# A change to a kernel

A Trainium2 kernel in raw Bass. Each change is traced through the code before it is run; then its result is given, and at the end why.

## The inputs

From the reference program:

~~~python
kernel_name = 'mk_metaformer_d1_conv_nchw512_42a2f5'
~~~

The reference program's inputs, by name, type and shape:

~~~text
x: float32 [16, 512, 32, 32]
L0_conv_w_qkv: float32 [1536, 512]
L0_conv_w_proj: float32 [512, 512]
L0_conv_b_proj: float32 [512]
L0_ffn_fc1_w: float32 [2048, 512]
L0_ffn_fc1_b: float32 [2048]
L0_ffn_fc2_w: float32 [256, 2048]
L0_ffn_fc2_b: float32 [256]
~~~

## The kernel

This version passes the check below. Parts that the changes do not touch are left out, as marked.

~~~python
from contextlib import ExitStack
import concourse.bass as bass
from concourse import mybir
F32 = mybir.dt.float32
F32R = mybir.dt.float32r
F16 = mybir.dt.float16
I32 = mybir.dt.int32
ALU = mybir.AluOpType
ACT = mybir.ActivationFunctionType
AX = mybir.AxisListType
RMAX = bass.bass_isa.ReduceOp.max
P = 128
B = 16
C = 512
J = C // P
N = 1024
H = N // 2
HD = 64
HEADS = C // HD
PAIRS = HEADS // 2
CHUNKS = N // P
HID = 2048
G = HID // P
M2 = C // 2
MT = M2 // P
T2 = N // 2
LN_C_EPS = 1e-6
LN_T_EPS = 1e-5
# ... lines 29 to 38 stand in the diff
    def at(self, b, n):
        return (b + (1 if self.primed else 0)) * self.per + n
def wait(eng, count, b, n):
    eng.wait_ge(count.sem, count.at(b, n))
class Norm:
    def __init__(self, nc, ctx, tag, eps, bank, ones):
        def sb(name, shape, dt=F32):
            return ctx.enter_context(nc.sbuf_tensor(f"{name}_{tag}", shape, dt))
# ... lines 47 to 59 stand in the diff
        self.centred = cnt("centred", 2)
        self.squared = cnt("squared", 2)
# ... lines 62 to 72 stand in the diff
            wait(pool, self.x_summed, b, h)
        elif not (isinstance(b, int) and b == 0):
            wait(pool, self.sq_summed, b - 1, 2)
        self.nc.gpsimd.tensor_tensor(self.pair_sum[:, :, :], x[:, 0:2, t], x[:, 2:4, t],
                                     ALU.add).then_inc(self.x_pair.sem, 1)
# ... lines 78 to 94 stand in the diff
        wait(act, self.centred, b, h + 1)
# ... lines 96 to 98 left out
    def pool_sq_sum(self, pool, b, h):
# ... lines 100 to 104 left out
        self.nc.gpsimd.tensor_tensor(self.pair_sum[:, :, :], self.sq[:, 0:2, :], self.sq[:, 2:4, :],
                                     ALU.add).then_inc(self.sq_pair.sem, 1)
        wait(pool, self.sq_pair, b, h + 1)
        self.nc.gpsimd.tensor_tensor(self.sq_sum[:, h, :], self.pair_sum[:, 0, :], self.pair_sum[:, 1, :],
# ... lines 109 to 139 stand in the diff
    nc.tensor.matmul(out, a_hi, b_lo, start=False, stop=False, skip_group_check=skip)
    return nc.tensor.matmul(out, a_lo, b_hi, start=False, stop=stop, skip_group_check=skip)
def attention(nc, x_dram, wqkv_dram, wproj_dram, bproj_dram, x1_dram):
    ctx = ExitStack()
    with ctx:
        def sb(name, shape, dt=F32):
            return ctx.enter_context(nc.sbuf_tensor(name, shape, dt))
        def sem(name):
            return ctx.enter_context(nc.semaphore(name))
        def cnt(name, per, primed=False):
            return Count(sem(name), per, primed)
# ... lines 151 to 161 left out
        e_tmp = sb("e_tmp", [P, 2, N])
        ek_hi = sb("ek_hi", [P, PAIRS, N], F32R)
        ek_lo = sb("ek_lo", [P, PAIRS, N], F32R)
# ... lines 165 to 170 left out
        qv_hi = sb("qv_hi", [P, PAIRS, P], F32R)
        qv_lo = sb("qv_lo", [P, PAIRS, P], F32R)
        mt_hi = sb("mt_hi", [P, PAIRS, C], F32R)
        mt_lo = sb("mt_lo", [P, PAIRS, C], F32R)
# ... lines 175 to 181 stand in the diff
        k_bias = sb("k_bias", [P, PAIRS])
        k_sum = sb("k_sum", [P, PAIRS])
        k_inv = sb("k_inv", [P, PAIRS])
        k_gain = sb("k_gain", [P, PAIRS])
        q_max = sb("q_max", [P, 2, HEADS])
        q_sum = sb("q_sum", [P, 2, HEADS])
# ... lines 188 to 196 stand in the diff
        w_ready = sem("w_ready")
        consts = sem("consts")
        xl = cnt("x_loaded", 16)
        x1_stored = cnt("x1_stored", 32)
        xs = cnt("x_scaled", 2)
        xhi = cnt("xn_hi_ready", 2)
        xlo = cnt("xn_lo_ready", 2)
        k_full = cnt("k_full", PAIRS)
        k_maxed = cnt("k_maxed", PAIRS)
# ... lines 206 to 212 stand in the diff
        q_shift = cnt("q_shifted", CHUNKS)
# ... lines 214 to 220 left out
        vn_lo_r = cnt("vn_lo_ready", CHUNKS, True)
# ... lines 222 to 229 stand in the diff
        o_full = cnt("o_full", J, True)
        x1_r = cnt("x1_ready", J, True)
        block = ctx.enter_context(nc.Block())
# ... lines 233 to 239 left out
        def _(sp):
# ... lines 241 to 248 left out
            def body(b, par, last):
                for half in range(2):
                    j = slice(2 * half, 2 * half + 2)
# ... lines 252 to 254 left out
                if not last:
                    sp.dma_start(xb[:, par, :, :], x_dram[b + 2]).then_inc(xl.sem, 16)
            batches(sp, body)
# ... lines 258 to 267 stand in the diff
            def norm_sums(b, par):
# ... lines 269 to 271 left out
            def xn_low(b, h):
                t = slice(h * H, h * H + H)
                wait(pool, xhi, b, h + 1)
                nc.gpsimd.tensor_tensor(xn_lo[:, :, t], xc[:, :, t], xn_hi[:, :, t],
                                        ALU.subtract).then_inc(xlo.sem, 1)
            def k_low(b, j):
                wait(pool, ek_hi_r, b, j + 1)
                nc.gpsimd.tensor_tensor(ek_lo[:, j, :], e_tmp[:, j % 2, :], ek_hi[:, j, :].bitcast(F32),
                                        ALU.subtract).then_inc(ek_lo_r.sem, 1)
            def v_low(b, t):
                wait(pool, vn_hi_r, b, t + 1)
                nc.gpsimd.tensor_tensor(vn_lo[:, t % 2, :], vn[:, t % 2, :], vn_hi[:, t % 2, :],
                                        ALU.subtract).then_inc(vn_lo_r.sem, 1)
# ... lines 285 to 289 left out
            def body(b, par, last):
                more = not (last and par)
                k_low(b, 0)
                k_low(b, 1)
                if more:
                    norm_sums(b + 1, 1 - par)
                for t in range(1, CHUNKS):
                    v_low(b, t - 1)
                    if more and t in (4, 5):
# ... lines 299 to 311 stand in the diff
                                 scale=w_scale).then_inc(wq_hi_done, 1)
            nc.scalar.activation(wp_hi[:, :, :], wp_st.rearrange("p (j n) -> p j n", j=PAIRS),
                                 ACT.Copy).then_inc(wq_hi_done, 1)
            def xn_high(b, h, free):
                t = slice(h * H, h * H + H)
                wait(act, xs, b, h + 1)
                if free is not None:
                    wait(act, k_full, free, PAIRS)
# ... lines 320 to 332 stand in the diff
            def q_high(b, t):
# ... lines 334 to 343 left out
            def v_high(b, t):
                wait(act, v_norm, b, t + 1)
                nc.scalar.activation(vn_hi[:, t % 2, :], vn[:, t % 2, :], ACT.Copy).then_inc(vn_hi_r.sem, 1)
            for h in range(2):
                norm.act_square(act, xc, 0, h)
            for h in range(2):
                norm.act_guess(act, 0, h)
            for h in range(2):
# ... lines 352 to 359 stand in the diff
                    q_high(b, t)
                    if t:
                        v_high(b, t - 1)
                    if more and t in (3, 4):
# ... lines 364 to 378 stand in the diff
                    for h in range(2):
# ... lines 380 to 382 left out
        def _(dve):
# ... lines 384 to 391 left out
            nc.vector.tensor_scalar(un_scale.bitcast(I32), exp_bits.bitcast(I32), 1.0, float(-24 * 2 ** 23),
                                    ALU.mult, ALU.add)
            nc.vector.tensor_scalar(m_scale.bitcast(I32), exp_bits.bitcast(I32), 1.0, float(-20 * 2 ** 23),
                                    ALU.mult, ALU.add)
            nc.vector.tensor_scalar(w_scale.bitcast(I32), exp_bits.bitcast(I32), -1.0, float(268 * 2 ** 23),
# ... lines 397 to 402 stand in the diff
                                           wq_hi[:, :, :].rearrange("p j n -> p (j n)"), ALU.mult,
                                           ALU.subtract).then_inc(w_ready, 2)
            dve.wait_ge(wq_hi_done, 2)
# ... lines 406 to 411 stand in the diff
                wait(dve, norm.squared, b, h + 1)
                nc.vector.scalar_tensor_tensor(
                    xc[:, :, t], xc[:, :, t], -0.5 * X_SCALE,
                    norm.m2r[:, :].unsqueeze(1).broadcast_to((P, J, H)), ALU.mult, ALU.mult).then_inc(xs.sem, 1)
# ... lines 416 to 420 left out
            def k_tile(b, j, s):
                wait(dve, k_full, b, j + 1)
                nc.vector.reduce_max(k_max[:, j:j + 1], ring[s % 3][:, :, :].rearrange("p a n -> p (a n)"),
                                     AX.X).then_inc(k_maxed.sem, 1)
                wait(dve, k_maxed, b, j + 1)
                nc.vector.tensor_scalar(k_bias[:, j:j + 1], k_max[:, j:j + 1], un_scale, -1.0, ALU.mult,
                                        ALU.mult).then_inc(k_biased.sem, 1)
# ... lines 428 to 431 left out
            def q_shift_chunk(b, t):
                bank = ring[(t + 2) % 3][:, 0, :]
                wait(dve, q_full, b, t + 1)
                nc.vector.reduce_max(q_max[:, t % 2, :], heads(bank), AX.X).then_inc(q_maxed.sem, 1)
                wait(dve, q_maxed, b, t + 1)
                if t >= 2:
                    wait(dve, eq_hi_r, b, t - 1)
                nc.vector.tensor_tensor(heads(eq[:, t % 2, :]), heads(bank), spread(q_max[:, t % 2, :]),
                                        ALU.subtract).then_inc(q_shift.sem, 1)
            def v_chunk(b, t):
                bank = ring[(t + 2) % 3][:, 1, :]
# ... lines 443 to 445 left out
                nc.vector.reciprocal(q_inv[:, t % 2, :], q_sum[:, t % 2, :]).then_inc(q_inved.sem, 1)
# ... lines 447 to 452 left out
                nc.vector.scalar_tensor_tensor(heads(vn[:, t % 2, :]), heads(bank), V_SCALE,
                                               spread(q_inv[:, t % 2, :]), ALU.mult,
                                               ALU.mult).then_inc(v_norm.sem, 1)
            def q_low(b, t):
                wait(dve, eq_hi_r, b, t + 1)
                nc.vector.scalar_tensor_tensor(eq_lo[:, t % 2, :], eq[:, t % 2, :], E_SCALE,
                                               eq_hi[:, t % 2, :], ALU.mult,
                                               ALU.subtract).then_inc(eq_lo_r.sem, 1)
# ... lines 461 to 467 stand in the diff
                k_tile(b, 0, 0)
                k_tile(b, 1, 1)
                for t in range(CHUNKS):
                    if more and t in (3, 4):
# ... lines 472 to 484 stand in the diff
                for d in range(2):
                    s = slice(d * HD, d * HD + HD)
# ... lines 487 to 500 stand in the diff
                                                   ALU.mult, ALU.subtract).then_inc(mt_lo_r.sem, 1)
                for j in range(J):
                    wait(dve, o_full, b, j + 1)
                    nc.vector.scalar_tensor_tensor(
                        xb[:, par, j, :], ring[(14 + j) % 3][:, :, :].rearrange("p a n -> p (a n)"),
                        bproj[:, j:j + 1], xb[:, par, j, :], ALU.add, ALU.add).then_inc(x1_r.sem, 1)
            batches(dve, body)
        @block.tensor
        def _(pe):
            pe.sem_inc(o_full.sem, J)
            pe.sem_inc(qv_used.sem, CHUNKS)
            pe.wait_ge(consts, 4)
            pe.wait_ge(w_ready, 4)
            def k_half(b, j, s, h):
                t = slice(h * H, h * H + H)
                w = slice(C + j * P, C + j * P + P)
                for c in range(J):
                    last = split3(nc, ring[s % 3][:, h, :], wq_hi[:, c, w], wq_lo[:, c, w], xn_hi[:, c, t],
                                  xn_lo[:, c, t], c == 0, c == J - 1)
                return last
            def chunk(b, t):
                ts = slice(t * P, t * P + P)
                for part, count in ((0, q_full), (1, v_full)):
                    w = slice(part * 2 * C, part * 2 * C + C)
                    for c in range(J):
                        last = split3(nc, ring[(t + 2) % 3][:, part, :], xn_hi[:, c, ts], xn_lo[:, c, ts],
                                      wq_hi[:, c, w], wq_lo[:, c, w], c == 0, c == J - 1)
                    last.then_inc(count.sem, 1)
            def qv_chunk(b, t):
# ... lines 530 to 534 left out
                for p in range(PAIRS):
                    s = slice(p * P, p * P + P)
                    last = split3(nc, qv_bank[:, p, :], eq_hi[:, i, s], eq_lo[:, i, s], vn_hi[:, i, s],
# ... lines 538 to 556 stand in the diff
                k.then_inc(k_full.sem, 1)
# ... lines 558 to 561 left out
                for t in range(CHUNKS):
                    if t == 0:
                        wait(pe, x1_r, b - 1, 4)
                    elif t < 3:
                        wait(pe, k_exp, b, t)
                    else:
                        wait(pe, v_norm, b, t - 2)
                    chunk(b, t)
# ... lines 570 to 576 stand in the diff
                for h in range(2):
# ... lines 578 to 585 left out
                for p in range(PAIRS):
                    if p == 0:
                        wait(pe, v_norm, b, 8)
                    if p == 2:
                        wait(pe, k_exp, b, 3)
                    split3(nc, ring[(12 + p // 2) % 3][:, p % 2, :], qv_hi[:, p, :], qv_lo[:, p, :],
                           wp_hi[:, p, :], wp_lo[:, p, :], True, True).then_inc(m_full.sem, 1)
                for j in range(J):
                    if j == 0:
                        wait(pe, k_exp, b, 4)
                    elif j == 3:
                        wait(pe, x1_r, b, 1)
                    js = slice(j * P, j * P + P)
# ... lines 599 to 605 stand in the diff
                                          ek_hi[:, p, t], ek_lo[:, p, t], p == 0, p == PAIRS - 1)
                    last.then_inc(o_full.sem, 1)
            batches(pe, body)
def feed_forward(nc, x1_dram, fc1t_dram, fc1b_dram, interp_dram, fc2t_dram, fc2b_dram, out_dram):
    ctx = ExitStack()
    with ctx:
        def sb(name, shape, dt=F32):
            return ctx.enter_context(nc.sbuf_tensor(name, shape, dt))
        def sem(name):
            return ctx.enter_context(nc.semaphore(name))
# ... lines 616 to 621 stand in the diff
        w2_lo = sb("w2_lo", [P, G, M2], F32R)
        xb = sb("fx", [P, J, N])
        zb = sb("zb", [P, 2, J, N])
# ... lines 625 to 631 stand in the diff
        gain = sb("gain", [P, N])
        pairc = sb("pairc", [P, MT, H])
        quad = sb("quad", [P, 2, MT, T2])
        ll_hi = sb("ll_hi", [P, MT, T2], F32R)
        ll_lo = sb("ll_lo", [P, MT, T2], F32R)
        ht = sb("ht", [P, 2, T2])
        h_hi = sb("h_hi", [P, 4, T2], F32R)
        h_lo = sb("h_lo", [P, 4, T2], F32R)
# ... lines 640 to 650 stand in the diff
        w1_hi_r = sem("w1_hi_ready")
        w1_lo_r = sem("w1_lo_ready")
# ... lines 653 to 655 left out
        meaned = cnt("mean_kept", 2)
        paired = cnt("channel_pairs", 2)
        pair_normed = cnt("pairs_normed", 2)
# ... lines 659 to 665 stand in the diff
        h_hi_r = cnt("h_hi_ready", G)
        h_lo_r = cnt("h_lo_ready", G, True)
        h_used = cnt("h_used", G, True)
        changed = cnt("change_raw", MT)
        halved = cnt("change_ready", MT)
        added = cnt("add_ready", MT)
# ... lines 672 to 683 left out
        def _(sp):
            sp.dma_start(w1_st, fc1t_dram).then_inc(w_in, 16)
            sp.dma_start(interp[:, :, :], interp_dram).then_inc(w_in, 16)
# ... lines 687 to 696 left out
            def body(b, par, last, first):
# ... lines 698 to 702 left out
                if last and par:
# ... lines 704 to 706 left out
            batches(sp, body)
# ... lines 708 to 714 stand in the diff
                    norm.pool_sum(pool, xb, b, h)
            def pair(b, par, h):
                t = slice(h * H, h * H + H)
                wait(pool, norm.centred, b, h + 1)
                if h:
                    wait(pool, quaded, b, h)
# ... lines 721 to 727 stand in the diff
                                        ALU.mult).then_inc(scaled.sem, 1)
# ... lines 729 to 735 left out
            pool.wait_ge(w1_full, MT * 4)
# ... lines 737 to 742 left out
        def _(act):
            act.wait_ge(consts, 2)
            act.wait_ge(w_in, 80)
            nc.scalar.activation(w2_hi[:, :, :], w2_st, ACT.Copy).then_inc(w2_hi_r, 1)
# ... lines 747 to 757 stand in the diff
                    wait(act, h_full, free, G)
                nc.scalar.activation(ll_hi[:, :, :], quad[:, par, :, :], ACT.Copy,
                                     scale=-0.25).then_inc(ll_hi_r.sem, 1)
            def hidden(b, g):
                wait(act, h_full, b, g + 1)
                if g >= 2:
# ... lines 764 to 770 stand in the diff
                    wait(act, h_used, b, g - 3)
                else:
                    wait(act, h_used, b - 1, G + g - 3)
                nc.scalar.activation(h_hi[:, g % 4, :], ht[:, g % 2, :], ACT.Copy).then_inc(h_hi_r.sem, 1)
# ... lines 775 to 782 stand in the diff
                for g in range(G):
                    if more and g in MEAN_AT:
# ... lines 785 to 792 stand in the diff
            batches(act, body)
        @block.vector
        def _(dve):
            dve.sem_inc(h_lo_r.sem, G)
            dve.wait_ge(w2_hi_r, 1)
            nc.vector.tensor_tensor(w2_lo[:, :, :], w2_st, w2_hi[:, :, :].bitcast(F32),
                                    ALU.subtract).then_inc(w2_lo_r, 1)
# ... lines 800 to 806 stand in the diff
                if h == 0:
# ... lines 808 to 827 stand in the diff
                nc.vector.scalar_tensor_tensor(ll_lo[:, :, :], quad[:, par, :, :], -0.25,
                                               ll_hi[:, :, :].bitcast(F32), ALU.mult,
                                               ALU.subtract).then_inc(ll_lo_r.sem, 1)
            def hidden_low(b, g):
# ... lines 832 to 847 stand in the diff
                    nc.vector.tensor_tensor(add[:, m, :].rearrange("p (t s) -> p t s", s=2),
                                            change[:, m, :].unsqueeze(2).broadcast_to((P, T2, 2)),
                                            mean[:, par, :].rearrange("p (t s) -> p t s", s=2),
                                            ALU.add).then_inc(added.sem, 1)
            def result(b, par, j):
                wait(dve, added, b, j // 2 + 1)
                wait(dve, scaled, b, j + 1)
                nc.vector.tensor_tensor(zb[:, par, j, :], zb[:, par, j, :], add[:, j // 2, :],
# ... lines 856 to 880 stand in the diff
            batches(dve, body)
        @block.tensor
        def _(pe):
            pe.sem_inc(h_used.sem, G)
            pe.wait_ge(w_in, 80)
# ... lines 886 to 922 stand in the diff
                more = not (last and par)
# ... lines 924 to 939 stand in the diff
    attention(nc, x.rearrange(by_batch, j=J), wqkv_t, wproj_t, bproj, scratch.rearrange(by_batch, j=J))
    feed_forward(nc, scratch.rearrange(by_batch, j=J), fc1_t, fc1_b, interp, fc2_t, fc2_b,
                 out.rearrange(by_batch, j=J))
def kernel(**inputs):
# ... lines 944 to 950 left out
    interp = np.zeros((C, M2), np.float32)
    interp[np.arange(C), at] = np.float32(1.0) - frac
# ... lines 953 to 964 left out
        "interp": tiles(by_tile(interp, MT)),
# ... lines 966 to 975 left out
~~~

## The check

Each version is built for the chip and then run in the instruction-level simulator with its race detector on. The run must end, and the outputs must be finite and agree with the reference within bounds. A version can fail by a data race, a semaphore race, a deadlock, NaN or inf, wrong values, a read of memory that it has not written, or a refusal by the build. The simulator fills memory that was never written with NaN and refuses most reads of bytes that still belong to an earlier tile. The race detector takes semaphore waits and drains, with what follows from them, as order. Queue order serves between TensorE's matmuls and transposes, except in the row-tile case below; on another engine it does not order a compute instruction's write after an earlier compute instruction's read, whatever the distance. It also counts as data races, when nothing orders them, two engines on one PSUM bank and 32-partition quadrant, reads included; two matmuls from different row tiles of one tiling mode into one bank and quadrant; and two Pool instructions in which different Q7 cores both read or both write the same 16 partitions, the cores being counted from each operand's start partition. A wait on an engine's compute instruction covers its earlier compute instructions. Most reads of SBUF or PSUM bytes last written under another tensor's name are refused, padding included.

## Change 1, to the kernel above

~~~diff
--- before.py
+++ after.py
@@ -29,10 +29,12 @@
 X_SCALE = 1024.0
 E_SCALE = 32768.0
 V_SCALE = 2.0 ** -19
-MEAN_PE = (4, 6)
-VAR_PE = (8, 11)
-MEAN_AT = (4, 6)
-VAR_AT = (8, 11)
+MEAN_PE = (6, 7)
+VAR_PE = (10, 11)
+MEAN_AT = (6, 7)
+GUESS_AT = 11
+NEWTON_AT = 11
+BAND_AT = (12, 13)
 class Count:
     def __init__(self, sem, per, primed=False):
         self.sem, self.per, self.primed = sem, per, primed
@@ -47,13 +49,15 @@
         def cnt(name, per):
             return Count(ctx.enter_context(nc.semaphore(f"{name}_{tag}")), per)
         self.nc, self.eps, self.bank, self.ones = nc, eps, bank, ones
+        self.banks = bank.shape[1]
+        self.units = 2 // self.banks
         self.pair_sum = sb("pair_sum", [P, 2, H])
         self.x_sum = sb("x_sum", [P, 2, H])
         self.sq = sb("sq", [P, J, H])
         self.sq_sum = sb("sq_sum", [P, 2, H])
-        self.r0 = sb("r0", [P, H])
-        self.step = sb("step", [P, H])
-        self.m2r = sb("m2r", [P, H])
+        self.eps_col = sb("eps_col", [P, 1])
+        self.r0 = sb("r0", [P, self.banks * H])
+        self.m2r = sb("m2r", [P, self.banks * H])
         self.x_pair = cnt("x_pair", 2)
         self.x_summed = cnt("x_summed", 2)
         self.mean = cnt("mean", 2)
@@ -62,11 +66,15 @@
         self.sq_pair = cnt("sq_pair", 2)
         self.sq_summed = cnt("sq_summed", 2)
         self.var = cnt("var", 2)
-        self.logged = cnt("logged", 2)
-        self.guessed = cnt("guessed", 2)
-        self.guess_sq = cnt("guess_sq", 2)
-        self.guess_err = cnt("guess_err", 2)
-        self.inv_dev = cnt("inv_dev", 2)
+        self.logged = cnt("logged", self.units)
+        self.guessed = cnt("guessed", self.units)
+        self.guess_sq = cnt("guess_sq", self.units)
+        self.guess_err = cnt("guess_err", self.units)
+        self.inv_dev = cnt("inv_dev", self.units)
+    def half_bank(self, h):
+        return self.bank[:, h % self.banks, :]
+    def unit_bank(self):
+        return self.bank[:, :, :].rearrange("p a n -> p (a n)")
     def pool_sum(self, pool, x, b, h):
         t = slice(h * H, h * H + H)
         if h:
@@ -78,17 +86,19 @@
         wait(pool, self.x_pair, b, h + 1)
         self.nc.gpsimd.tensor_tensor(self.x_sum[:, h, :], self.pair_sum[:, 0, :], self.pair_sum[:, 1, :],
                                      ALU.add).then_inc(self.x_summed.sem, 1)
-    def pe_mean(self, pe, b, h, bank_free=None):
+    def pe_mean(self, pe, b, h):
         wait(pe, self.x_summed, b, h + 1)
-        if bank_free is not None:
-            bank_free(pe, b, h)
-        self.nc.tensor.matmul(self.bank[:, :], self.ones[:, :], self.x_sum[:, h, :], start=True,
+        if h and self.banks == 1:
+            wait(pe, self.centred, b, h)
+        elif not (isinstance(b, int) and b == 0):
+            wait(pe, self.guess_err, b - 1, self.units)
+        self.nc.tensor.matmul(self.half_bank(h), self.ones[:, :], self.x_sum[:, h, :], start=True,
                               stop=True).then_inc(self.mean.sem, 1)
     def dve_centre(self, dve, x, out, b, h):
         t = slice(h * H, h * H + H)
         wait(dve, self.mean, b, h + 1)
         self.nc.vector.tensor_tensor(out[:, :, t], x[:, :, t],
-                                     self.bank[:, :].unsqueeze(1).broadcast_to((P, J, H)),
+                                     self.half_bank(h).unsqueeze(1).broadcast_to((P, J, H)),
                                      ALU.subtract).then_inc(self.centred.sem, 1)
     def act_square(self, act, xc, b, h):
         t = slice(h * H, h * H + H)
@@ -109,31 +119,35 @@
                                      ALU.add).then_inc(self.sq_summed.sem, 1)
     def pe_var(self, pe, b, h):
         wait(pe, self.sq_summed, b, h + 1)
-        if h:
+        if self.banks == 2:
+            wait(pe, self.centred, b, h + 1)
+        elif h:
             wait(pe, self.guess_err, b, h)
         else:
             wait(pe, self.centred, b, 2)
-        self.nc.tensor.matmul(self.bank[:, :], self.ones[:, :], self.sq_sum[:, h, :], start=True,
+        self.nc.tensor.matmul(self.half_bank(h), self.ones[:, :], self.sq_sum[:, h, :], start=True,
                               stop=True).then_inc(self.var.sem, 1)
-    def act_guess(self, act, b, h):
-        wait(act, self.var, b, h + 1)
-        if h:
-            wait(act, self.inv_dev, b, h)
-        self.nc.scalar.activation(self.r0[:, :], self.bank[:, :], ACT.Ln,
-                                  bias=self.eps_col).then_inc(self.logged.sem, 1)
-        wait(act, self.logged, b, h + 1)
+    def act_guess(self, act, b, u):
+        if self.units == 1:
+            self.nc.scalar.preload_act_table_set("natural_log_exp_and_others")
+        wait(act, self.var, b, 2 if self.units == 1 else u + 1)
+        if u:
+            wait(act, self.inv_dev, b, u)
+        self.nc.scalar.activation(self.r0[:, :], self.unit_bank(), ACT.Ln,
+                                  bias=self.eps_col[:, 0:1]).then_inc(self.logged.sem, 1)
+        wait(act, self.logged, b, u + 1)
         self.nc.scalar.activation(self.r0[:, :], self.r0[:, :], ACT.Exp,
                                   scale=-0.5).then_inc(self.guessed.sem, 1)
-    def dve_newton(self, dve, b, h):
+    def dve_newton(self, dve, b, u):
         nc = self.nc
-        wait(dve, self.guessed, b, h + 1)
-        nc.vector.tensor_tensor(self.step[:, :], self.r0[:, :], self.r0[:, :],
+        wait(dve, self.guessed, b, u + 1)
+        nc.vector.tensor_tensor(self.m2r[:, :], self.r0[:, :], self.r0[:, :],
                                 ALU.mult).then_inc(self.guess_sq.sem, 1)
-        wait(dve, self.guess_sq, b, h + 1)
-        nc.vector.scalar_tensor_tensor(self.step[:, :], self.bank[:, :], self.eps, self.step[:, :],
+        wait(dve, self.guess_sq, b, u + 1)
+        nc.vector.scalar_tensor_tensor(self.m2r[:, :], self.unit_bank(), self.eps, self.m2r[:, :],
                                        ALU.add, ALU.mult).then_inc(self.guess_err.sem, 1)
-        wait(dve, self.guess_err, b, h + 1)
-        nc.vector.scalar_tensor_tensor(self.m2r[:, :], self.step[:, :], 3.0, self.r0[:, :],
+        wait(dve, self.guess_err, b, u + 1)
+        nc.vector.scalar_tensor_tensor(self.m2r[:, :], self.m2r[:, :], 3.0, self.r0[:, :],
                                        ALU.subtract, ALU.mult).then_inc(self.inv_dev.sem, 1)
 def split3(nc, out, a_hi, a_lo, b_hi, b_lo, start, stop, skip=False):
     nc.tensor.matmul(out, a_hi, b_hi, start=start, stop=False, skip_group_check=skip)
@@ -175,7 +189,6 @@
         ones = sb("ones", [P, P])
         bproj = sb("bproj", [P, J])
         small = sb("small", [P, 8])
-        eps_col = sb("eps_col", [P, 1])
         row_max, all_max, exp_bits = small[:, 0:1], small[:, 1:2], small[:, 2:3]
         w_scale, un_scale, m_scale = small[:, 3:4], small[:, 4:5], small[:, 5:6]
         k_max = sb("k_max", [P, PAIRS])
@@ -188,9 +201,8 @@
         q_inv = sb("q_inv", [P, 2, HEADS])
         ring = [ctx.enter_context(nc.psum_tensor(f"ring{i}", [P, 2, H], F32)) for i in range(3)]
         qv_bank = ctx.enter_context(nc.psum_tensor("qv_bank", [P, PAIRS, P], F32))
-        nbank = ctx.enter_context(nc.psum_tensor("norm_bank", [P, H], F32))
+        nbank = ctx.enter_context(nc.psum_tensor("norm_bank", [P, 1, H], F32))
         norm = Norm(nc, ctx, "a", LN_C_EPS, nbank, ones)
-        norm.eps_col = eps_col[:, 0:1]
         w_in = sem("w_in")
         prep = sem("prep")
         wq_hi_done = sem("wq_hi_done")
@@ -206,7 +218,7 @@
         k_biased = cnt("k_biased", PAIRS)
         k_exp = cnt("k_exp", PAIRS)
         ek_hi_r = cnt("ek_hi_ready", PAIRS)
-        ek_lo_r = cnt("ek_lo_ready", PAIRS, True)
+        ek_lo_r = cnt("ek_lo_ready", PAIRS - 1, True)
         q_full = cnt("q_full", CHUNKS)
         v_full = cnt("v_full", CHUNKS)
         q_maxed = cnt("q_maxed", CHUNKS)
@@ -222,8 +234,9 @@
         qv_used = cnt("qv_used", CHUNKS, True)
         qv_hi_r = cnt("qv_hi_ready", 2)
         qv_lo_r = cnt("qv_lo_ready", 2, True)
-        k_inved = cnt("k_inverted", 1)
-        k_gained = cnt("k_gain_ready", 1)
+        k_inved = cnt("k_inverted", 2)
+        k_gained = cnt("k_gain_ready", 2)
+        ek_last = cnt("ek_last_ready", 1, True)
         m_full = cnt("m_full", PAIRS)
         mt_hi_r = cnt("mt_hi_ready", PAIRS)
         mt_lo_r = cnt("mt_lo_ready", PAIRS)
@@ -258,10 +271,10 @@
         @block.gpsimd
         def _(pool):
             nc.gpsimd.memset(ones[:, :], 1.0 / C).then_inc(consts, 1)
-            nc.gpsimd.memset(eps_col[:, :], LN_C_EPS).then_inc(consts, 1)
+            nc.gpsimd.memset(norm.eps_col[:, :], LN_C_EPS).then_inc(consts, 1)
             nc.gpsimd.memset(qv_hi[:, :, :].bitcast(F32), 0.0).then_inc(consts, 1)
             nc.gpsimd.memset(qv_lo[:, :, :].bitcast(F32), 0.0).then_inc(consts, 1)
-            pool.sem_inc(ek_lo_r.sem, PAIRS)
+            pool.sem_inc(ek_lo_r.sem, PAIRS - 1)
             pool.sem_inc(vn_lo_r.sem, CHUNKS)
             pool.wait_ge(prep, 1)
             nc.gpsimd.partition_all_reduce(all_max, row_max, P, RMAX).then_inc(prep, 1)
@@ -299,13 +312,13 @@
                         norm.pool_sq_sum(pool, b + 1, t - 4)
                 v_low(b, CHUNKS - 1)
                 k_low(b, 2)
-                k_low(b, 3)
                 if more:
                     for h in range(2):
                         xn_low(b + 1, h)
             batches(pool, body)
         @block.scalar
         def _(act):
+            nc.scalar.preload_act_table_set("natural_log_exp_and_others")
             act.wait_ge(consts, 4)
             act.wait_ge(prep, 5)
             nc.scalar.activation(wq_hi[:, :, :], wq_st.rearrange("p (j n) -> p j n", j=J), ACT.Copy,
@@ -320,13 +333,16 @@
                 nc.scalar.activation(xn_hi[:, :, t], xc[:, :, t], ACT.Copy).then_inc(xhi.sem, 1)
             def k_tile(b, j, s):
                 wait(act, k_biased, b, j + 1)
-                if j < 2:
-                    wait(act, ek_lo_r, b - 1, j + 3)
+                if j == 0:
+                    wait(act, ek_lo_r, b - 1, 3)
+                elif j == 1:
+                    wait(act, ek_last, b - 1, 1)
                 else:
                     wait(act, ek_lo_r, b, j - 1)
                 nc.scalar.activation(e_tmp[:, j % 2, :], ring[s % 3][:, :, :].rearrange("p a n -> p (a n)"),
                                      ACT.Exp, bias=k_bias[:, j:j + 1], scale=un_scale,
                                      accum_out=k_sum[:, j:j + 1]).then_inc(k_exp.sem, 1)
+            def k_high(b, j):
                 wait(act, k_exp, b, j + 1)
                 wait(act, o_full, b - 1, J)
                 nc.scalar.activation(ek_hi[:, j, :], e_tmp[:, j % 2, :], ACT.Copy).then_inc(ek_hi_r.sem, 1)
@@ -352,8 +368,9 @@
                 xn_high(0, h, None)
             def body(b, par, last):
                 more = not (last and par)
-                k_tile(b, 0, 0)
-                k_tile(b, 1, 1)
+                for j in range(2):
+                    k_tile(b, j, j)
+                    k_high(b, j)
                 for t in range(CHUNKS):
                     if more and t in (6, 7):
                         norm.act_guess(act, b + 1, t - 6)
@@ -364,15 +381,19 @@
                         norm.act_square(act, xc, b + 1, t - 3)
                 v_high(b, CHUNKS - 1)
                 k_tile(b, 2, 10)
+                k_high(b, 2)
                 wait(act, qv_used, b, CHUNKS)
                 for d in range(2):
                     s = slice(d * HD, d * HD + HD)
                     nc.scalar.activation(qv_hi[s, :, s], qv_bank[s, :, s], ACT.Copy).then_inc(qv_hi_r.sem, 1)
-                k_tile(b, 3, 11)
                 for p in range(PAIRS):
+                    if p == 2:
+                        k_tile(b, 3, 11)
+                    if p == 3:
+                        k_high(b, 3)
                     wait(act, m_full, b, p + 1)
-                    if p == 0:
-                        wait(act, k_gained, b, 1)
+                    if p in (0, 3):
+                        wait(act, k_gained, b, 1 + p // 3)
                     nc.scalar.activation(mt_hi[:, p, :], ring[(12 + p // 2) % 3][:, p % 2, :], ACT.Copy,
                                          scale=k_gain[:, p:p + 1]).then_inc(mt_hi_r.sem, 1)
                 if more:
@@ -397,6 +418,7 @@
                                     ALU.mult, ALU.add).then_inc(prep, 1)
             dve.wait_ge(prep, 5)
             dve.sem_inc(x1_r.sem, J)
+            dve.sem_inc(ek_last.sem, 1)
             dve.sem_inc(qv_lo_r.sem, 2)
             dve.wait_ge(wq_hi_done, 1)
             nc.vector.scalar_tensor_tensor(wq_lo[:, :, :].rearrange("p j n -> p (j n)"), wq_st, w_scale,
@@ -406,6 +428,12 @@
             nc.vector.tensor_tensor(wp_lo[:, :, :].rearrange("p j n -> p (j n)"), wp_st,
                                     wp_hi[:, :, :].rearrange("p j n -> p (j n)").bitcast(F32),
                                     ALU.subtract).then_inc(w_ready, 2)
+            def newton(b, h):
+                if h:
+                    wait(dve, xs, b, h)
+                elif not (isinstance(b, int) and b == 0):
+                    wait(dve, xs, b - 1, 2)
+                norm.dve_newton(dve, b, h)
             def x_scale(b, h):
                 t = slice(h * H, h * H + H)
                 wait(dve, norm.inv_dev, b, h + 1)
@@ -461,7 +489,7 @@
             for h in range(2):
                 centre(0, 0, h)
             for h in range(2):
-                norm.dve_newton(dve, 0, h)
+                newton(0, h)
                 x_scale(0, h)
             def body(b, par, last):
                 more = not (last and par)
@@ -472,13 +500,14 @@
                         if t == 3:
                             wait(dve, xlo, b, 2)
                         centre(b + 1, 1 - par, t - 3)
+                    q_shift_chunk(b, t)
                     if more and t in (6, 7):
-                        norm.dve_newton(dve, b + 1, t - 6)
-                        x_scale(b + 1, t - 6)
-                    q_shift_chunk(b, t)
+                        newton(b + 1, t - 6)
                     if t:
                         v_chunk(b, t - 1)
                         q_low(b, t - 1)
+                    if more and t in (6, 7):
+                        x_scale(b + 1, t - 6)
                 v_chunk(b, CHUNKS - 1)
                 q_low(b, CHUNKS - 1)
                 k_tile(b, 2, 10)
@@ -487,14 +516,22 @@
                     wait(dve, qv_hi_r, b, 2)
                     nc.vector.tensor_tensor(qv_lo[s, :, s], qv_bank[s, :, s], qv_hi[s, :, s].bitcast(F32),
                                             ALU.subtract).then_inc(qv_lo_r.sem, 1)
+                def k_gains(n, js):
+                    wait(dve, k_exp, b, js.stop)
+                    nc.vector.reciprocal(k_inv[:, js], k_sum[:, js]).then_inc(k_inved.sem, 1)
+                    wait(dve, k_inved, b, n)
+                    nc.vector.tensor_scalar(k_gain[:, js], k_inv[:, js], m_scale, None,
+                                            ALU.mult).then_inc(k_gained.sem, 1)
+                k_gains(1, slice(0, 3))
                 k_tile(b, 3, 11)
-                wait(dve, k_exp, b, PAIRS)
-                nc.vector.reciprocal(k_inv[:, :], k_sum[:, :]).then_inc(k_inved.sem, 1)
-                wait(dve, k_inved, b, 1)
-                nc.vector.tensor_scalar(k_gain[:, :], k_inv[:, :], m_scale, None,
-                                        ALU.mult).then_inc(k_gained.sem, 1)
-                wait(dve, k_gained, b, 1)
                 for p in range(PAIRS):
+                    if p == 3:
+                        k_gains(2, slice(3, 4))
+                        wait(dve, ek_hi_r, b, PAIRS)
+                        nc.vector.tensor_tensor(ek_lo[:, 3, :], e_tmp[:, 1, :], ek_hi[:, 3, :].bitcast(F32),
+                                                ALU.subtract).then_inc(ek_last.sem, 1)
+                    if p in (0, 3):
+                        wait(dve, k_gained, b, 1 + p // 3)
                     wait(dve, mt_hi_r, b, p + 1)
                     nc.vector.scalar_tensor_tensor(mt_lo[:, p, :], ring[(12 + p // 2) % 3][:, p % 2, :],
                                                    k_gain[:, p:p + 1], mt_hi[:, p, :].bitcast(F32),
@@ -538,19 +575,12 @@
                                   vn_lo[:, i, s], t == 0 and p == 0, t == CHUNKS - 1, True)
                 last.then_inc(qv_used.sem, 1)
             for h in range(2):
-                norm.pe_mean(pe, 0, h, lambda e, b, h: wait(e, norm.centred, b, h) if h else None)
+                norm.pe_mean(pe, 0, h)
             for h in range(2):
                 norm.pe_var(pe, 0, h)
-            def mean_bank_free(e, b, h):
-                if h:
-                    wait(e, norm.centred, b, h)
-                else:
-                    wait(e, norm.guess_err, b - 1, 2)
             def body(b, par, last):
                 more = not (last and par)
-                for h in range(2):
-                    wait(pe, xhi, b, h + 1)
-                    wait(pe, xlo, b, h + 1)
+                wait(pe, xlo, b, 2)
                 wait(pe, x1_r, b - 1, 2)
                 for h in range(2):
                     k = k_half(b, 0, 0, h)
@@ -570,7 +600,7 @@
                     if t >= 2:
                         qv_chunk(b, t - 2)
                     if more and t in (2, 3):
-                        norm.pe_mean(pe, b + 1, t - 2, mean_bank_free)
+                        norm.pe_mean(pe, b + 1, t - 2)
                     if more and t in (5, 6):
                         norm.pe_var(pe, b + 1, t - 5)
                 wait(pe, v_norm, b, 6)
@@ -599,7 +629,10 @@
                     for p in range(PAIRS):
                         if j == 0:
                             wait(pe, mt_lo_r, b, p + 1)
-                            wait(pe, ek_lo_r, b, p + 1)
+                            if p < 3:
+                                wait(pe, ek_lo_r, b, p + 1)
+                            else:
+                                wait(pe, ek_last, b, 1)
                         for h in range(2):
                             t = slice(h * H, h * H + H)
                             last = split3(nc, ring[(14 + j) % 3][:, h, :], mt_hi[:, p, js], mt_lo[:, p, js],
@@ -616,6 +649,7 @@
         def cnt(name, per, primed=False):
             return Count(sem(name), per, primed)
         LAG = 3
+        HB = 4
         w1_hi = sb("w1_hi", [P, MT, HID], F32R)
         w1_lo = sb("w1_lo", [P, MT, HID], F32R)
         w2_hi = sb("w2_hi", [P, G, M2], F32R)
@@ -625,7 +659,6 @@
         w1_st = zb[:, :, :, :].rearrange("p a j n -> p (a j n)").rearrange("p (j n) -> p j n", j=J)
         w2_st = xb[:, :, :].rearrange("p j n -> p (j n)").rearrange("p (g m) -> p g m", g=G)
         ones = sb("f_ones", [P, P])
-        eps_col = sb("f_eps_col", [P, 1])
         fc1b = sb("fc1b", [P, G])
         fc2b = sb("fc2b", [P, MT])
         mean = sb("mean_row", [P, 2, N])
@@ -640,11 +673,10 @@
         change = sb("change", [P, MT, T2])
         add = sb("add", [P, MT, N])
         interp = add[:, 0, :].rearrange("p (j m) -> p j m", j=J)
-        hbank = [ctx.enter_context(nc.psum_tensor(f"hbank{i}", [P, T2], F32)) for i in range(3)]
-        obank = ctx.enter_context(nc.psum_tensor("obank", [P, 2, MT, T2], F32))
-        nbank = ctx.enter_context(nc.psum_tensor("f_norm_bank", [P, H], F32))
+        hbank = [ctx.enter_context(nc.psum_tensor(f"hbank{i}", [P, T2], F32)) for i in range(HB)]
+        obank = ctx.enter_context(nc.psum_tensor("obank", [P, MT, T2], F32))
+        nbank = ctx.enter_context(nc.psum_tensor("f_norm_bank", [P, 2, H], F32))
         norm = Norm(nc, ctx, "b", LN_T_EPS, nbank, ones)
-        norm.eps_col = eps_col[:, 0:1]
         w_in = sem("f_w_in")
         consts = sem("f_consts")
         w1_full = sem("w1_full")
@@ -659,7 +691,7 @@
         quaded = cnt("quads", 2)
         ll_hi_r = cnt("ll_hi_ready", 1)
         ll_lo_r = cnt("ll_lo_ready", 1)
-        gained = cnt("gain_ready", 2)
+        gained = cnt("gain_ready", 1)
         scaled = cnt("x_gained", 4)
         h_full = cnt("h_full", G)
         h_act = cnt("h_gelu", G)
@@ -708,7 +740,7 @@
         @block.gpsimd
         def _(pool):
             nc.gpsimd.memset(ones[:, :], 1.0 / C).then_inc(consts, 1)
-            nc.gpsimd.memset(eps_col[:, :], LN_T_EPS).then_inc(consts, 1)
+            nc.gpsimd.memset(norm.eps_col[:, :], LN_T_EPS).then_inc(consts, 1)
             def sums(b, par):
                 wait(pool, xl, b, 16)
                 for h in range(2):
@@ -721,7 +753,7 @@
                 nc.gpsimd.tensor_tensor(pairc[:, :, :], xb[:, 0:4:2, t], xb[:, 1:4:2, t],
                                         ALU.add).then_inc(paired.sem, 1)
             def gains(b, par, j):
-                wait(pool, gained, b, 2)
+                wait(pool, gained, b, 1)
                 if not (isinstance(b, int) and b < 2):
                     wait(pool, z_stored[par], b - par - 2, 32)
                 nc.gpsimd.tensor_tensor(zb[:, par, j, :], xb[:, j, :], gain[:, :],
@@ -747,11 +779,11 @@
             for i in range(MT * 4):
                 m, n = i // 4, i % 4
                 act.wait_ge(w1_full, i + 1)
-                nc.scalar.activation(w1_hi[:, m, n * H:n * H + H], hbank[i % 3][:, :],
+                nc.scalar.activation(w1_hi[:, m, n * H:n * H + H], hbank[i % HB][:, :],
                                      ACT.Copy).then_inc(w1_hi_r, 1)
             def keep_mean(b, par, h):
                 wait(act, norm.centred, b, h + 1)
-                nc.scalar.activation(mean[:, par, h * H:h * H + H], nbank[:, :], ACT.Copy).then_inc(meaned.sem, 1)
+                nc.scalar.activation(mean[:, par, h * H:h * H + H], nbank[:, h, :], ACT.Copy).then_inc(meaned.sem, 1)
             def ll_high(b, par, free):
                 wait(act, quaded, b, 2)
                 if free is not None:
@@ -764,7 +796,7 @@
                     wait(act, h_lo_r, b, g - 1)
                 else:
                     wait(act, h_lo_r, b - 1, G + g - 1)
-                nc.scalar.activation(ht[:, g % 2, :], hbank[g % 3][:, :], ACT.Gelu,
+                nc.scalar.activation(ht[:, g % 2, :], hbank[g % HB][:, :], ACT.Gelu,
                                      bias=fc1b[:, g:g + 1]).then_inc(h_act.sem, 1)
                 wait(act, h_act, b, g + 1)
                 if g >= 4:
@@ -775,8 +807,7 @@
             for h in range(2):
                 keep_mean(0, 0, h)
                 norm.act_square(act, xb, 0, h)
-            for h in range(2):
-                norm.act_guess(act, 0, h)
+            norm.act_guess(act, 0, 0)
             ll_high(0, 0, None)
             def body(b, par, last, first):
                 more = not (last and par)
@@ -785,8 +816,8 @@
                         h = MEAN_AT.index(g)
                         keep_mean(b + 1, 1 - par, h)
                         norm.act_square(act, xb, b + 1, h)
-                    if more and g in VAR_AT:
-                        norm.act_guess(act, b + 1, VAR_AT.index(g))
+                    if more and g == GUESS_AT:
+                        norm.act_guess(act, b + 1, 0)
                     hidden(b, g)
                 if more:
                     ll_high(b + 1, 1 - par, b)
@@ -800,7 +831,7 @@
             for i in range(MT * 4):
                 m, n = i // 4, i % 4
                 dve.wait_ge(w1_hi_r, i + 1)
-                nc.vector.tensor_tensor(w1_lo[:, m, n * H:n * H + H], hbank[i % 3][:, :],
+                nc.vector.tensor_tensor(w1_lo[:, m, n * H:n * H + H], hbank[i % HB][:, :],
                                         w1_hi[:, m, n * H:n * H + H].bitcast(F32),
                                         ALU.subtract).then_inc(w1_lo_r, 1)
             def centre(b, par, h):
@@ -808,20 +839,22 @@
                     wait(dve, xl, b, 16)
                 wait(dve, norm.x_pair, b, h + 1)
                 norm.dve_centre(dve, xb, xb, b, h)
+            def gain_row(b):
+                nc.vector.tensor_scalar(gain[:, :], norm.m2r[:, :], -0.5, 1.0, ALU.mult,
+                                        ALU.add).then_inc(gained.sem, 1)
             def low_band(b, par, h):
                 t = slice(h * H, h * H + H)
                 t2 = slice(h * H // 2, h * H // 2 + H // 2)
-                norm.dve_newton(dve, b, h)
-                wait(dve, norm.inv_dev, b, h + 1)
+                wait(dve, norm.inv_dev, b, 1)
                 wait(dve, paired, b, h + 1)
                 nc.vector.tensor_tensor(pairc[:, :, :], pairc[:, :, :],
-                                        norm.m2r[:, :].unsqueeze(1).broadcast_to((P, MT, H)),
+                                        norm.m2r[:, t].unsqueeze(1).broadcast_to((P, MT, H)),
                                         ALU.mult).then_inc(pair_normed.sem, 1)
+                if h == 0:
+                    gain_row(b)
                 wait(dve, pair_normed, b, h + 1)
                 nc.vector.tensor_tensor(quad[:, par, :, t2], pairc[:, :, 0:H:2], pairc[:, :, 1:H:2],
                                         ALU.add).then_inc(quaded.sem, 1)
-                nc.vector.tensor_scalar(gain[:, t], norm.m2r[:, :], -0.5, 1.0, ALU.mult,
-                                        ALU.add).then_inc(gained.sem, 1)
             def ll_low(b, par):
                 wait(dve, ll_hi_r, b, 1)
                 wait(dve, quaded, b, 2)
@@ -832,16 +865,17 @@
                 wait(dve, h_hi_r, b, g + 1)
                 nc.vector.tensor_tensor(h_lo[:, g % 4, :], ht[:, g % 2, :], h_hi[:, g % 4, :].bitcast(F32),
                                         ALU.subtract).then_inc(h_lo_r.sem, 1)
-            def result_add(b, par):
+            def result_change(b, par):
                 wait(dve, h_used, b, G)
                 for m in range(MT):
                     nc.vector.scalar_tensor_tensor(change[:, m, :], quad[:, par, m, :], 0.25,
-                                                   obank[:, par, m, :], ALU.mult,
+                                                   obank[:, m, :], ALU.mult,
                                                    ALU.add).then_inc(changed.sem, 1)
                 for m in range(MT):
                     wait(dve, changed, b, m + 1)
                     nc.vector.tensor_scalar(change[:, m, :], change[:, m, :], fc2b[:, m:m + 1], 0.5,
                                             ALU.add, ALU.mult).then_inc(halved.sem, 1)
+            def result_add(b, par):
                 wait(dve, meaned, b, 2)
                 for m in range(MT):
                     wait(dve, halved, b, m + 1)
@@ -856,25 +890,31 @@
                                         ALU.add).then_inc(z_r.sem, 1)
             for h in range(2):
                 centre(0, 0, h)
+            norm.dve_newton(dve, 0, 0)
             for h in range(2):
                 low_band(0, 0, h)
             ll_low(0, 0)
             def body(b, par, last, first):
                 more = not (last and par)
                 for g in range(G):
-                    if not first and g == LAG:
+                    if not first and g == 0:
+                        result_change(b - 1, 1 - par)
+                    if not first and g == 1:
                         result_add(b - 1, 1 - par)
-                    if not first and g == LAG + 1:
-                        for j in range(J):
+                    if not first and g in (2, 3):
+                        for j in range(2 * g - 4, 2 * g - 2):
                             result(b - 1, 1 - par, j)
                     if more and g in MEAN_AT:
                         centre(b + 1, 1 - par, MEAN_AT.index(g))
-                    if more and g in VAR_AT:
-                        low_band(b + 1, 1 - par, VAR_AT.index(g))
+                    if more and g == NEWTON_AT:
+                        norm.dve_newton(dve, b + 1, 0)
+                    if more and g in BAND_AT:
+                        low_band(b + 1, 1 - par, BAND_AT.index(g))
                     hidden_low(b, g)
                 if more:
                     ll_low(b + 1, 1 - par)
                 else:
+                    result_change(b, par)
                     result_add(b, par)
                     for j in range(J):
                         result(b, par, j)
@@ -886,37 +926,34 @@
             pe.wait_ge(consts, 2)
             for i in range(MT * 4):
                 m, n = i // 4, i % 4
-                if i >= 3:
-                    pe.wait_ge(w1_lo_r, i - 2)
+                if i >= HB:
+                    pe.wait_ge(w1_lo_r, i - HB + 1)
                 for c in range(J):
-                    last = nc.tensor.matmul(hbank[i % 3][:, :], interp[:, c, m * P:m * P + P],
+                    last = nc.tensor.matmul(hbank[i % HB][:, :], interp[:, c, m * P:m * P + P],
                                             w1_st[:, c, n * H:n * H + H], start=c == 0, stop=c == J - 1)
                 last.then_inc(w1_full, 1)
             pe.wait_ge(w1_lo_r, MT * 4)
             pe.wait_ge(w2_lo_r, 1)
             for h in range(2):
-                norm.pe_mean(pe, 0, h, lambda e, b, h: wait(e, meaned, b, h) if h else None)
+                norm.pe_mean(pe, 0, h)
             wait(pe, meaned, 0, 2)
             for h in range(2):
                 norm.pe_var(pe, 0, h)
-            def mean_bank_free(e, b, h):
-                if h:
-                    wait(e, meaned, b, h)
-                else:
-                    wait(e, norm.guess_err, b - 1, 2)
             def fc1(b, g):
-                if g >= 3:
-                    wait(pe, h_act, b, g - 2)
+                if g >= HB:
+                    wait(pe, h_act, b, g - HB + 1)
                 gs = slice(g * P, g * P + P)
                 for m in range(MT):
-                    last = split3(nc, hbank[g % 3][:, :], w1_hi[:, m, gs], w1_lo[:, m, gs], ll_hi[:, m, :],
+                    last = split3(nc, hbank[g % HB][:, :], w1_hi[:, m, gs], w1_lo[:, m, gs], ll_hi[:, m, :],
                                   ll_lo[:, m, :], m == 0, m == MT - 1)
                 last.then_inc(h_full.sem, 1)
-            def fc2(b, par, g):
+            def fc2(b, g, first):
                 wait(pe, h_lo_r, b, g + 1)
+                if g == 0 and not first:
+                    wait(pe, changed, b - 1, MT)
                 for m in range(MT):
                     ms = slice(m * P, m * P + P)
-                    last = split3(nc, obank[:, par, m, :], w2_hi[:, g, ms], w2_lo[:, g, ms],
+                    last = split3(nc, obank[:, m, :], w2_hi[:, g, ms], w2_lo[:, g, ms],
                                   h_hi[:, g % 4, :], h_lo[:, g % 4, :], g == 0, g == G - 1)
                 last.then_inc(h_used.sem, 1)
             def body(b, par, last, first):
@@ -924,16 +961,16 @@
                 wait(pe, ll_lo_r, b, 1)
                 for g in range(G):
                     if more and g in MEAN_PE:
-                        norm.pe_mean(pe, b + 1, MEAN_PE.index(g), mean_bank_free)
+                        norm.pe_mean(pe, b + 1, MEAN_PE.index(g))
                     if more and g in VAR_PE:
                         if g == VAR_PE[0]:
                             wait(pe, meaned, b + 1, 2)
                         norm.pe_var(pe, b + 1, VAR_PE.index(g))
                     fc1(b, g)
                     if g >= LAG:
-                        fc2(b, par, g - LAG)
+                        fc2(b, g - LAG, first)
                 for g in range(G - LAG, G):
-                    fc2(b, par, g)
+                    fc2(b, g, first)
             batches(pe, body)
 def program(nc, x, wqkv_t, wproj_t, bproj, fc1_t, fc1_b, interp, fc2_t, fc2_b, scratch, out):
     by_batch = "b (p j) n -> b p j n"
~~~

### Trace

1. Hunks in order.
- Constants: MEAN_PE (6,7), VAR_PE (10,11), MEAN_AT (6,7), GUESS_AT, NEWTON_AT 11, BAND_AT (12,13).
- Norm: bank becomes 3-D, `banks`/`units`, `eps_col` moves in, `step` is dropped and `m2r` is used in place; five counts go to `units` per batch; waits of pe_mean, pe_var, act_guess change.
- Attention: nbank [P,1,H]; `ek_lo_r` 3 per batch, new `ek_last`; k_inved/k_gained 2 per batch; k_tile split into k_tile and k_high; k_tile 3 moved into the m loop; ek_lo[:,3] moves from Pool to DVE; `newton` wrapper; PE drops the xhi wait; table preload.
- Feed-forward: hbank 4, obank [P,MT,T2], nbank [P,2,H]; gain in one row; results split over g 0 to 3; fc2 waits `changed`.

2. Space. Feed-forward PSUM: 4+2+2 = 8 banks; attention: 6+1+1 = 8. Feed-forward SBUF in KiB: w1 32, w2 32, xb 16, zb 32, mean 8, gain 4, pairc 4, quad 8, ll 8, ht 4, h 16, change 4, add 8 make 176. Norm has pair_sum 4, x_sum 4, sq 8, sq_sum 4, r0 4, m2r 4, making 28. Then 204 KiB = 208896 bytes, plus ones 512, fc1b 64, fc2b 8, eps 4: 209484. The Trainium skill gives about 208 KiB = 212992, so about 3.5 KB remain. Attention shrinks by `step`.

3. Attention norm: banks 1, units 2, r0 and m2r [P,512]. Is m2r overwritten while x_scale reads it? `newton` waits `xs` b,h for h=1, and b-1,2 for h=0, so each earlier x_scale is complete. The three in-place steps each wait guess_sq, then guess_err. r0 at u=1 waits inv_dev; at u=0 the `var` wait follows PE's `centred` wait, a DVE instruction later than the last inv_dev.

4. Deadlock around t=6,7? PE t=5 issues var half 0. ACT t=6 guesses before q_high(6). DVE t=6 runs q_shift_chunk(6), which needs q_full 7 (PE chunk 6, issued before pe_var half 1) and eq_hi_r 5 (earlier). Then newton, v_chunk(5), q_low(5), x_scale. PE's var half 1 waits guess_err 1, which newton gives. ACT t=7 needs var 2 and inv_dev 1, both available; DVE t=7 newton needs xs 1 from the end of t=6. No cycle.

5. e_tmp slots. j=0 waits ek_lo_r(b-1,3): value 3b+3; at b=0 the priming of 3 meets it. It covers k_low(b-1,2), the last reader of slot 0. j=1 waits ek_last(b-1,1): b+1, primed 1, covering DVE's read of slot 1. j=2 waits ek_lo_r(b,1), j=3 ek_lo_r(b,2): the right slots. Pool now gives three increments, `pool.sem_inc(ek_lo_r.sem, PAIRS - 1)` agrees.

6. ek_lo[:,3] on DVE: does PE of batch b-1 still read it? k_high 3 executes `wait(act, o_full, b - 1, J)` before ek_hi_r 4, and DVE waits `ek_hi_r, b, PAIRS`. PE then waits ek_last(b,1) = b+2 for p=3, met by the priming plus b+1 increments.

7. The m loop. DVE: k_gains(1) needs k_exp 3 (ACT k_tile 2), then k_tile 3 gives k_biased 4, then mt_lo for p=0,1,2. ACT p=0 needs m_full 1 and k_gained 1; p=2 runs k_tile 3 (k_biased 4 is already on DVE's path before its p loop). p=3: ACT runs k_high 3 first, needing k_exp 4; DVE k_gains(2) needs k_exp 4, then ek_hi_r 4, then mt_hi_r 4; ACT mt_hi 3 needs k_gained 2, which DVE issues before the ek_hi_r wait. It progresses. PE's M for p=2 needs only k_exp 3, and k_exp 4 is asked only at o j=0.
k_gain column 3 is written while columns 0 to 2 are read: disjoint bytes. Next batch's writes to k_gain follow DVE's o_full wait, behind PE's mt_lo_r waits; k_sum 0:3 and 3:4 are read after counts 3 and 4.
Bank check: p=0..3 occupy four distinct banks of ring 0 and 1; k_tile 3 is on ring 2, and o j=0 on ring 2 waits k_exp 4.

8. PE dropping xhi: xn_low on Pool waits `xhi, b, h + 1` before its xlo increment, so xlo 2 implies both halves.

9. Feed-forward norm banks. pe_mean(b+1,h) waits guess_err(b,1), the last reader of the double bank; ACT's Ln precedes it through `guessed`. keep_mean reads bank h after centred h+1, so DVE and ACT are serial on it. PE's var waits meaned 2 plus centred, so neither reader is left. At batch 0 the two means go to different banks, thus no wait is needed. DVE reads half 0 while PE writes half 1: different banks.

10. m2r and gain. gain_row reads all of m2r after `inv_dev, b, 1`; is that read ordered before the next newton's write? pair_normed(b,2), issued after gain_row, is waited by DVE, and a wait on a compute instruction covers earlier compute instructions of that engine. gain itself is read by Pool gains(b); the reload of xb is in left-out lines of SP, but DVE's centre waits xl(b+1), whose load replaces the xb those gains read, before gain_row(b+1). The printed `paired` wait adds Pool order; its body order is not printed. gained is incremented once per batch and waited as 1.

11. obank single. fc2(b,0) at PE g=3 waits changed(b-1,2); DVE issues result_change at g=0 after h_used(b-1,16), which PE's tail produced. fc1(b,0..3) needs nothing from it. start=True per m clears its own bank. `change` rewritten one batch later follows the `added` waits; `add` follows twelve hidden_low rounds with ACT, which itself waits h_lo_r. mean slot 1-par is read at g=1, rewritten at g=6 after centred(b+1).
quad[1-par]: read at g=0, waited through `changed`, rewritten at g=12.

12. hbank of 4: fc1 g=4 waits h_act 1, g=15 waits 12. g=0..3 rests on `wait(pe, ll_lo_r, b, 1)`, since ll_low(b) follows hidden_low(15), which waits h_hi_r 16, itself after h_act 16. Weight preparation: i=4 waits w1_lo_r 1, i=7 waits 4.

13. Feed-forward order: PE g=6 gives mean 1 before fc1(6); DVE centre, ACT keep_mean and square follow; g=10,11 give var; ACT guesses at g=11 before hidden(11), DVE newton at g=11, bands at 12 and 13 with Pool's pair 1 waiting quaded 1. PE reaches g=11 with h_act 7 and h_lo_r 8. No cycle. z results for j = 0,1 at g=2 and 2,3 at g=3.

14. Tables: the named set holds Ln and Exp per the Trainium skill, and Copy is in every set; Gelu needs another load, which the build normally places. The preload method's internals are not printed.

15. No fault follows from the printed lines. The riskiest new access is DVE's write of ek_lo[:,3] with its e_tmp slot, closed by `wait(dve, ek_hi_r, b, PAIRS)` and `wait(act, ek_last, b - 1, 1)`. Residual doubt is the preload call and left-out Pool order. The forecast is a pass.

Verdict before the run: it passes the check (chance of passing: 87 in 100).

### Result

The version passed the check.

## Why change 1 passed

A near version failed with a data race:

~~~text
RaceCondition: Single-core race (core 0)
WRITE(m2r_a) without proper synchronization with prior op READ(m2r_a) which is DVE instruction #14, but this WRITE is only synchronized with DVE instructions through #13.
Prior Instruction I-1029 : DVE TensorScalarPtr wait:S[squared_a]>=1 out=[dt.float32@xc_set:[[4096, 128], [1024, 4], [1, 512]]] in=[dt.float32@xc_set:[[4096, 128], [1024, 4], [1, 512]], -512, dt.float32@m2r_a_set:[[512, 128], [0, 4], [1, 512]]] op0=AluOpType.mult reverse0=False op1=AluOpType.mult reverse1=False apply_transpose=False is_tensor_scalar_addr=False is_scalar_tensor_tensor=True is_tensor_tensor_scan=False negate_second_output=False  update:S[x_scaled]++1
[cut]
~~~

From that version to this one:

~~~diff
--- before.py
+++ after.py
@@ -129,9 +129,9 @@
                               stop=True).then_inc(self.var.sem, 1)
     def act_guess(self, act, b, u):
+        if self.units == 1:
+            self.nc.scalar.preload_act_table_set("natural_log_exp_and_others")
         wait(act, self.var, b, 2 if self.units == 1 else u + 1)
         if u:
             wait(act, self.inv_dev, b, u)
-        if self.units == 1:
-            self.nc.scalar.preload_act_table_set("natural_log_exp_and_others")
         self.nc.scalar.activation(self.r0[:, :], self.unit_bank(), ACT.Ln,
                                   bias=self.eps_col[:, 0:1]).then_inc(self.logged.sem, 1)
@@ -429,4 +429,10 @@
                                     wp_hi[:, :, :].rearrange("p j n -> p (j n)").bitcast(F32),
                                     ALU.subtract).then_inc(w_ready, 2)
+            def newton(b, h):
+                if h:
+                    wait(dve, xs, b, h)
+                elif not (isinstance(b, int) and b == 0):
+                    wait(dve, xs, b - 1, 2)
+                norm.dve_newton(dve, b, h)
             def x_scale(b, h):
                 t = slice(h * H, h * H + H)
@@ -484,5 +490,5 @@
                 centre(0, 0, h)
             for h in range(2):
-                norm.dve_newton(dve, 0, h)
+                newton(0, h)
                 x_scale(0, h)
             def body(b, par, last):
@@ -497,5 +503,5 @@
                     q_shift_chunk(b, t)
                     if more and t in (6, 7):
-                        norm.dve_newton(dve, b + 1, t - 6)
+                        newton(b + 1, t - 6)
                     if t:
                         v_chunk(b, t - 1)
@@ -575,7 +581,5 @@
             def body(b, par, last):
                 more = not (last and par)
-                for h in range(2):
-                    wait(pe, xhi, b, h + 1)
-                    wait(pe, xlo, b, h + 1)
+                wait(pe, xlo, b, 2)
                 wait(pe, x1_r, b - 1, 2)
                 for h in range(2):
~~~

The most fragile point is reusing `m2r` in place of the dropped `step`. The first instruction of `dve_newton` now writes `m2r`, while the preceding half's `x_scale` reads it, both on DVE. `newton` orders them: `wait(dve, xs, b, h)` for the second half and `wait(dve, xs, b - 1, 2)` across batches.

The near version called `norm.dve_newton` without that wrapper. Its message names a read of `m2r_a` by I-1029, which waits `squared_a` >= 1 and increments `x_scaled`: the first half's `x_scale`, DVE #14. The racing write is not printed. By the printed code it is the `guess_sq` product of `norm.dve_newton(dve, 0, 1)`, since every later write of `m2r` is behind a wait that covers a DVE instruction after #14. Its `guessed` wait reaches back through ACT's `wait(act, self.inv_dev, b, u)` only to an earlier DVE instruction, which fits "only synchronized with DVE instructions through #13".

The deciding rule is the check's: off TensorE, queue order does not order a compute instruction's write after an earlier compute instruction's read.

In the original kernel the first two Newton instructions wrote `step`. `m2r` was written third, after `guess_sq` and `guess_err` waits that cover the earlier `x_scale`.

The feed-forward norm needs no wrapper: `wait(dve, pair_normed, b, h + 1)` at h=1 covers `gain_row`. The moved preload and shortened PE waits do not touch this race.

The trace in hindsight. Step 3 decided it: it asked whether `m2r` is overwritten under `x_scale` and closed it with the `xs` waits, the lines the near version lacked. Its sentence "The three in-place steps each wait guess_sq, then guess_err" is wrong as written: the first step waits only `guessed`, the second `guess_sq` and the third `guess_err`, which is why the first needs the `xs` wait.

Step 11 is false in "twelve hidden_low rounds": from the last `result` at g=3 come `hidden_low` 3 to 15, thirteen, plus `hidden_low` 0 of the next batch, fourteen before `result_add` at g=1. The ordering stands.

Step 15 ranked `ek_lo[:,3]` riskiest; the near run points to `m2r`.

Step 10 leaned partly on left-out SP and Pool lines for `gain`, and step 14 on the unprinted preload and builder. The pass settles both doubts for the simulator; no chip run is shown.

To carry over. When a scratch buffer is dropped and its result buffer is used in place, check the first new write against the previous trip's last reader on the same engine, and require a wait or an explicit drain that covers that reader.
